# A change to a kernel

A Trainium2 kernel in raw Bass. Each change is traced through the code before it is run; then its result is given, and at the end why.

## The inputs

From the reference program:

~~~python
kernel_name = 'mk_cond_resid_d2_seqx_r2_25264b'
_drawn_inputs = setup_inputs
def setup_inputs(seed: int=0):
    np.random.seed(seed)
    _w = jnp.asarray
    def _rec_inputs():
        import jax
        import jax.numpy as jnp
        _rk = jax.random.key(seed)
        x = -7.109e-05 + 0.9999 * jax.random.normal(jax.random.fold_in(_rk, 1), (32, 512, 512), jnp.float32)
        _lenS = 512 - jax.random.randint(jax.random.fold_in(_rk, 7), (32,), 0, max(1, 512 // 4) + 1, jnp.int32)
        _lenS2 = 512 - jax.random.randint(jax.random.fold_in(_rk, 8), (32,), 0, max(1, 512 // 4) + 1, jnp.int32)
        itok_B_0_8 = jax.random.randint(jax.random.fold_in(_rk, 11), (32,), 0, 9, jnp.int32)
        itok_B_0_30 = jax.random.randint(jax.random.fold_in(_rk, 12), (32,), 0, 31, jnp.int32)
        return (x, itok_B_0_8, itok_B_0_30)
    x, itok_B_0_8, itok_B_0_30 = _rec_inputs()
    def _L0_cond_setup():
        import jax, jax.numpy as jnp
        import numpy as np
        LN_EPS = 1e-05
        key = jax.random.key(seed)
        ks = jax.random.split(key, 8)
        B, S, H, A, L = (32, 1024, 512, 128, 10)
        return {'hidden_states': jax.random.normal(ks[0], (B, S, H), dtype=jnp.float32), 'language_ids': jax.random.randint(ks[1], (B,), 0, L, dtype=jnp.int64), 'W1': jax.random.normal(ks[2], (L, H, A), dtype=jnp.float32) * (1.0 / np.sqrt(H)), 'b1': jnp.zeros((L, A), dtype=jnp.float32), 'W2': jax.random.normal(ks[3], (L, A, H), dtype=jnp.float32) * (1.0 / np.sqrt(A)), 'b2': jnp.zeros((L, H), dtype=jnp.float32), 'gamma': jnp.ones((L, H), dtype=jnp.float32), 'beta': jnp.zeros((L, H), dtype=jnp.float32)}
    _L0_cond_all = _L0_cond_setup()
    _L0_cond_in = {k: v for k, v in _L0_cond_all.items() if k in ('W1', 'b1', 'W2', 'b2', 'gamma', 'beta')}
    del _L0_cond_all
    def _L1_cond_setup():
        import jax, jax.numpy as jnp
        import numpy as np
        C, I, O = (32, 512, 512)
        B, T = (64, 256)
        key = jax.random.key(seed)
        kx, kc, kw, kb = jax.random.split(key, 4)
        x = jax.random.normal(kx, (B, T, I), dtype=jnp.float32)
        cat_ids = jax.random.randint(kc, (B,), 0, C)
        W = 0.02 * jax.random.normal(kw, (C, I, O), dtype=jnp.float32)
        b = jnp.zeros((C, O), dtype=jnp.float32)
        return {'x': x, 'cat_ids': cat_ids, 'W': W, 'b': b}
    _L1_cond_all = _L1_cond_setup()
    _L1_cond_in = {k: v for k, v in _L1_cond_all.items() if k in ('W', 'b')}
    del _L1_cond_all
    return {'x': x, 'itok_B_0_8': itok_B_0_8, 'itok_B_0_30': itok_B_0_30, 'L0_cond_W1': _L0_cond_in['W1'], 'L0_cond_b1': _L0_cond_in['b1'], 'L0_cond_W2': _L0_cond_in['W2'], 'L0_cond_b2': _L0_cond_in['b2'], 'L0_cond_gamma': _L0_cond_in['gamma'], 'L0_cond_beta': _L0_cond_in['beta'], 'L1_cond_W': _L1_cond_in['W'], 'L1_cond_b': _L1_cond_in['b']}
def setup_inputs(seed=0):
    import zlib
    import numpy as np
    out = dict(_drawn_inputs(seed))
    spreads = {'L0_cond_b1': (0.0, 0.1),
     'L0_cond_b2': (0.0, 0.1),
     'L0_cond_gamma': (1.0, 0.2),
     'L0_cond_beta': (0.0, 0.1),
     'L1_cond_b': (0.0, 0.1)}
    factors = {}
    for name, (base, spread) in spreads.items():
        noise = np.random.default_rng([zlib.crc32(name.encode()), seed]).standard_normal(out[name].shape)
        drawn = base * np.exp(spread * noise) if base else spread * noise
        out[name] = jnp.asarray(drawn.astype(out[name].dtype))
    for name, factor in factors.items():
        out[name] = (out[name] * factor).astype(out[name].dtype)
    return out
~~~

## The kernel

This version passes the check below. Parts that the changes do not touch are left out, as marked.

~~~python
import concourse.bass as bass
from concourse import mybir
from contextlib import ExitStack
ROUND = 6
class Step:
    def __init__(self, h, p):
        self.h, self.p = h, p
        self.b, self.x = p % 2, p % 3
    def sample(self, back):
        return ROUND * self.h + (self.p - back)
    def pairs(self, back):
        return ROUND // 2 * self.h + (self.p - back) // 2
    def thirds(self, back):
        return ROUND // 3 * self.h + (self.p - back) // 3
    def count(self, per, back, more):
        return (ROUND * per) * self.h + (per * (self.p - back) + more)
    def since(self, k):
        return ROUND * self.h + self.p >= k if isinstance(self.h, int) else k <= 2 + ROUND
    def last(self, s):
        return isinstance(self.h, int) and ROUND * self.h + self.p == s
def adapter_then_conditional_linear(nc, x, lang_ids, cat_ids, W1, b1, W2, b2, gamma, beta, W, b, out):
    F32 = mybir.dt.float32
    F32R = mybir.dt.float32r
    I32 = mybir.dt.int32
    ALU = mybir.AluOpType
    ACT = mybir.ActivationFunctionType
    S, T, H = x.shape
    L, _, A = W1.shape
    G = W.shape[0]
    P = 128
    NT = T // P
    NC = H // P
    NP = 2 * NC + 1
    NS = 4
    EPS = 1e-5
    assert A == P and NT == 4 and NC == 4 and S % ROUND == 2 and S > 2 * ROUND
    NQ, SQ = 4, 32
    NB = T // SQ
# ... lines 39 to 43 left out
    def quad(n):
        return slice(n * SQ, (n + 1) * SQ)
    ctx = ExitStack()
    with ctx:
        def sb(name, shape, dt=F32):
            return ctx.enter_context(nc.sbuf_tensor(name, shape, dt))
        def bank(name):
            return ctx.enter_context(nc.psum_tensor(name, [P, 512], F32))
        def sem(name):
            return ctx.enter_context(nc.semaphore(name))
        x_tok = [sb(f"x_tok{i}", [P, NT, H]) for i in range(2)]
        w1_raw = [sb(f"w1_raw{i}", [P, NC, A]) for i in range(2)]
# ... lines 56 to 59 left out
        params = [sb(f"params{i}", [P, NP]) for i in range(3)]
        x_quad = [sb(f"x_quad{i}", [P, NB, NC * SQ]) for i in range(2)]
        xT = [sb(f"xT{i}", [P, NC, T]) for i in range(3)]
# ... lines 63 to 68 left out
        hT_hi = sb("hT_hi", [P, T], F32R)
        hT_lo = sb("hT_lo", [P, T], F32R)
# ... lines 71 to 89 left out
        zeros = y[:, 0, 0:P]
        param_table = sb("param_table", [P, L, NP])
        y_bank = [bank(f"y_bank{i}") for i in range(2)]
        n_bank = [bank(f"n_bank{i}") for i in range(2)]
        d_bank = [bank(f"d_bank{i}") for i in range(2)]
        o_bank = [bank(f"o_bank{i}") for i in range(2)]
        neg_mean_copy, var_eps, newton, newton2 = (d_bank[1][:, n * NT:(n + 1) * NT] for n in range(4))
        def b2_of(k):
            return b_bc[1] if k.since(1) and not k.since(2) else b2_bc
        def first_xT_bank(c):
            return [*n_bank, *o_bank][c]
        def x2_tile(t):
            return out_half[t // 2][:, t % 2, :]
        def third_xT_bank(c):
            return [d_bank[0], *o_bank, n_bank[0]][c]
        table_bank = y_bank[1]
        def norm_bank(k, c):
            return y_bank[c - 2] if c >= 2 and not k.since(2) else n_bank[c % 2]
        def by_chunk(k):
            return k.since(3) and not k.last(S)
        def up_bank(k):
            return n_bank[1] if k.since(1) and not k.since(2) else d_bank[0]
        def last_columns(half):
            return slice(half * H // 2, (half + 1) * H // 2)
        def last_bank(half):
            return [o_bank[1], n_bank[0]][half]
        def down_bank(t):
            return [d_bank[1], *y_bank, d_bank[0]][t]
        lang_in = sem("lang_in")
        cat_in = sem("cat_in")
        rows_in = sem("rows_in")
        first_x_in = [sem(f"first_x_in{t}") for t in range(NT - 1)]
        first_b1_in = [sem(f"first_b1_in{i}") for i in range(2)]
        xq_in = [sem(f"xq_in{i}") for i in range(2)]
        x2_in = sem("x2_in")
        x_in = [sem(f"x_in{i}") for i in range(2)]
        w1_in = [sem(f"w1_in{i}") for i in range(2)]
        w2_in = [sem(f"w2_in{i}") for i in range(2)]
        b2_in = [sem(f"b2_in{i}") for i in range(2)]
        params_in = [sem(f"params_in{i}") for i in range(3)]
        w_in = [sem(f"w_in{i}") for i in range(2)]
        b_in = [sem(f"b_in{i}") for i in range(2)]
        stored = [sem(f"stored{i}") for i in range(2)]
        table_turned = sem("table_turned")
        first_xT_turned = sem("first_xT_turned")
        up_done = sem("up_done")
        down_done = sem("down_done")
        nT_done = sem("nT_done")
        linear_done = sem("linear_done")
        w2_hi_done = sem("w2_hi_done")
        norm_done = sem("norm_done")
        x1_hi_done = sem("x1_hi_done")
        w_hi_done = sem("w_hi_done")
        relu_done = sem("relu_done")
        h_hi_done = sem("h_hi_done")
        sq_done = sem("sq_done")
        std_done = sem("std_done")
        zeros_done = sem("zeros_done")
        table_done = sem("table_done")
        xT_done = sem("xT_done")
        x1_done = sem("x1_done")
        x1_lo_done = sem("x1_lo_done")
        h_lo_done = sem("h_lo_done")
        y_done = sem("y_done")
        mean_done = sem("mean_done")
        stat_done = sem("stat_done")
        rstd_only_done = sem("rstd_only_done")
        rstd_done = sem("rstd_done")
        out_done = sem("out_done")
        ident_done = sem("ident_done")
        w2_lo_done = sem("w2_lo_done")
        first_w2_lo_done = sem("first_w2_lo_done")
        diag_done = sem("diag_done")
        x_b2_done = sem("x_b2_done")
        w_lo_done = sem("w_lo_done")
        w1_hi_done = sem("w1_hi_done")
        xs_hi_done = sem("xs_hi_done")
        w1_lo_done = sem("w1_lo_done")
        xs_lo_done = sem("xs_lo_done")
        OUT_CREDIT = 2
        STORE_CREDIT = 16
        block = ctx.enter_context(nc.Block())
        @block.sync
        def _(sp):
            def sample_id(which, s, count):
                return sp.value_load(ids[0:1, which, bass.ds(s, 1)], min_val=0, max_val=count - 1)
            def load_x_quads(s, p):
                for n in range(NQ):
                    sp.dma_start(x_quad[p][quad(n), :, :],
                                 x_quads[bass.ds(s, 1), n].rearrange("o j b f -> j (o b) f")
                                 ).then_inc(xq_in[p], 16)
            def load_x(s, p):
                sp.dma_start(x_tok[p][:, :, :], x_rows[bass.ds(s, 1)].rearrange("o p t h -> p (o t) h")
                             ).then_inc(x_in[p], 16)
            def load_w1(lang, p):
                sp.dma_start(w1_raw[p][:, :, :], w1_rows[bass.ds(lang, 1)].rearrange("o p c a -> p (o c) a")
                             ).then_inc(w1_in[p], 16)
            def load_w2(lang, p):
                sp.dma_start(w2_raw[p][:, :], W2[bass.ds(lang, 1)].rearrange("o a h -> (o a) h")
                             ).then_inc(w2_in[p], 16)
            def load_b2(lang, p, dst=b2_bc):
                sp.dma_start(dst[:, :], b2[bass.ds(lang, 1)].to_broadcast([P, H])
                             ).then_inc(b2_in[p], 16)
            def load_params(lang, p):
                sp.dma_start(params[p][:, :], param_table[:, bass.ds(lang, 1), :].rearrange("p o n -> p (o n)")
                             ).then_inc(params_in[p], 16)
            def load_w(g, p):
                sp.dma_start(w_raw[p][:, :, :], w_rows[bass.ds(g, 1)].rearrange("o p c h -> p (o c) h")
                             ).then_inc(w_in[p], 16)
            def load_b(g, p):
                sp.dma_start(b_bc[p][:, :], b[bass.ds(g, 1)].to_broadcast([P, H])).then_inc(b_in[p], 16)
            def store(k, back, half, lo=0, hi=2):
                sp.wait_ge(out_done, k.count(NT, back, 2 * half + hi + OUT_CREDIT))
                dst = out_rows[bass.ds(k.sample(back), 1)].rearrange("o p t h -> p (o t) h")
                sp.dma_start(dst[:, 2 * half + lo:2 * half + hi, :], out_half[half][:, lo:hi, :]
                             ).then_inc(stored[half], 16)
            def step(h, p, quads=True, loads=True, w_load=True, turn=True, linear=True):
                k = Step(h, p)
# ... lines 208 to 240 left out
                if quads:
                    sp.wait_ge(xT_done, k.count(NC, 0, NC))
                    load_x_quads(k.sample(-2), p)
                if w_load and not k.since(2):
# ... lines 245 to 259 left out
            sp.dma_start(params[0][:, 2 * NC:NP], b1[bass.ds(lang0, 1)].rearrange("o a -> a o")
                         ).then_inc(first_b1_in[0], 16)
            load_x(1, 1)
            lang1 = sample_id(0, 1, L)
# ... lines 264 to 268 left out
            sp.dma_start(params[1][:, 2 * NC:NP], b1[bass.ds(lang1, 1)].rearrange("o a -> a o")
                         ).then_inc(first_b1_in[1], 16)
            for half in range(2):
                sp.dma_start(out_half[half][:, :, :], x_rows[2, :, 2 * half:2 * half + 2, :]).then_inc(x2_in, 16)
            sp.wait_ge(table_done, 1)
            for lang, p in ((lang0, 0), (lang1, 1)):
# ... lines 275 to 291 left out
            for half in range(2):
                sp.wait_ge(out_done, last.count(NT, 2, NT + half + OUT_CREDIT))
                sp.dma_start(out_rows[S - 1, :, NT - 1, last_columns(half)], out_half[1][:, 1, last_columns(half)]
                             ).then_inc(stored[1], 16)
# ... lines 296 to 298 left out
        def _(pool):
# ... lines 300 to 307 left out
            def low_w2(p, count):
                pool.wait_ge(w2_hi_done, count)
                pool.tensor_tensor(w2_lo[p][:, :], w2_raw[p][:, :], w2_hi[p][:, :].bitcast(F32),
                                   ALU.subtract).then_inc(w2_lo_done, 1)
            def low_w1(k):
                pool.wait_ge(w1_hi_done, k.count(1, 2, 0))
                pool.tensor_tensor(w1_lo[:, :, :], w1_raw[1 - k.b][:, 0:NS, :], w1_hi[:, :, :].bitcast(F32),
                                   ALU.subtract).then_inc(w1_lo_done, 1)
            def low_xs(k):
                pool.wait_ge(xs_hi_done, k.count(1, 2, 0))
                pool.tensor_tensor(xs_lo[:, :, :], xT[(k.x + 1) % 3][:, 0:NS, :], xs_hi[:, :, :].bitcast(F32),
                                   ALU.subtract).then_inc(xs_lo_done, 1)
            def step(h, p, adapter=True, turn=True, follow=True):
                k = Step(h, p)
                p, q = k.b, 1 - k.b
                def plus_identity():
                    pool.wait_ge(w_in[q], 16 * k.pairs(1) + 16)
                    raw = w_raw[q][:, :, :]
                    blocks = bass.AP(raw.tensor, raw.offset, [[NC * H, P], [H + 1, NC], [NC, P]])
                    pool.tensor_tensor(blocks, blocks,
                                       ident[:, :].rearrange("p (o n) -> p o n", o=1).to_broadcast([P, NC, P]),
                                       ALU.add).then_inc(diag_done, 1)
                def plus_b2(t):
                    if t == 0:
                        pool.wait_ge(x_in[p], 16 * k.pairs(0) + 16)
                        pool.wait_ge(b2_in[p], 16 * k.pairs(0) + 16)
                        if not k.since(2):
                            pool.wait_ge(first_xT_turned, k.count(NC, 0, NC))
                    pool.tensor_tensor(x_tok[p][:, t, :], x_tok[p][:, t, :], b2_of(k)[:, :],
                                       ALU.add).then_inc(x_b2_done, 1)
                def plus_b2_pair(t):
                    if t == 0:
                        if k.last(2):
                            pool.wait_ge(sq_done, NT)
                            pool.wait_ge(x2_in, 32)
                        else:
                            pool.wait_ge(x_in[p], 16 * (k.pairs(0) if p == 0 else k.pairs(-2)))
                        pool.wait_ge(b2_in[p], 16 * k.pairs(0) + 16)
                    pair = x_tok[p][:, t:t + 2, :]
                    pool.tensor_tensor(pair, out_half[t // 2][:, :, :] if k.last(2) else pair, b2_of(k)[:, :].rearrange("p (o h) -> p o h", o=1
                                       ).to_broadcast([P, 2, H]), ALU.add).then_inc(x_b2_done, 2)
                def low_w_pair(c):
                    pool.wait_ge(w_hi_done, k.count(2, 1, c // 2 + 1))
                    pool.tensor_tensor(w_lo[q][:, c:c + 2, :], w_raw[q][:, c:c + 2, :],
                                       w_hi[q][:, c:c + 2, :].bitcast(F32), ALU.subtract).then_inc(w_lo_done, 2)
                def low_w(c):
                    if c % 2 == 0:
                        pool.wait_ge(w_hi_done, k.count(2, 1, c // 2 + 1))
                    pool.tensor_tensor(w_lo[q][:, c, :], w_raw[q][:, c, :],
                                       w_hi[q][:, c, :].bitcast(F32), ALU.subtract).then_inc(w_lo_done, 1)
                if not k.since(2):
                    plus_b2(0)
# ... lines 360 to 401 left out
        def _(act):
            def high_w2(p, pairs, k=None):
                act.wait_ge(w2_in[p], 16 * pairs + 16)
                if k is not None and k.since(1):
                    act.wait_ge(down_done, k.count(NT, 0, 0))
                act.activation(w2_hi[p][:, :], w2_raw[p][:, :], ACT.Copy).then_inc(w2_hi_done, 1)
            def high_w2_of_next(k):
                high_w2(1 - k.b, k.pairs(-1), k)
            def normalise(k, t):
                if t == 0:
                    act.wait_ge(rstd_done, k.count(1, 0, 0))
                    if k.since(2):
                        act.wait_ge(nT_done, k.count(NC, 1, 0))
                dst, src = norm[:, t, :], y[:, t, :]
                if by_chunk(k):
                    dst, src = (dst.rearrange("p (c f) -> p c f", c=NC), src.rearrange("p (f c) -> p c f", c=NC))
                act.activation(dst, src, ACT.Identity, scale=rstd[:, t:t + 1],
                               bias=neg_mean_rstd[:, t:t + 1]).then_inc(norm_done, 1)
            def high_w(k, c):
                q = 1 - k.b
                if c == 0:
                    if k.since(2):
                        act.wait_ge(out_done, k.count(NT, 2, OUT_CREDIT))
                    act.wait_ge(diag_done, k.count(1, 0, 0))
                act.activation(w_hi[q][:, c:c + 2, :], w_raw[q][:, c:c + 2, :], ACT.Copy).then_inc(w_hi_done, 1)
            def high_x1(k, c):
                q = 1 - k.b
                if c == 0:
                    act.wait_ge(params_in[(k.x + 2) % 3], 16 * k.thirds(1) + 16)
                act.wait_ge(x1_done, k.count(NC, 1, c + 1))
                act.activation(x1T_hi[q][:, c, :], norm_bank(k, c)[:, :], ACT.Identity,
                               bias=params[(k.x + 2) % 3][:, NC + c:NC + c + 1]).then_inc(x1_hi_done, 1)
            def relu(k):
                act.wait_ge(up_done, k.count(1, 0, 1))
                if k.since(2):
                    act.wait_ge(params_in[k.x], 16 * k.thirds(0) + 16)
                else:
                    act.wait_ge(first_b1_in[k.b], 16)
                act.activation(up_bank(k)[:, :], up_bank(k)[:, :], ACT.Relu,
                               bias=params[k.x][:, 2 * NC:NP]).then_inc(relu_done, 1)
                act.wait_ge(relu_done, k.count(1, 0, 1))
                act.activation(hT_hi[:, :], up_bank(k)[:, :], ACT.Copy).then_inc(h_hi_done, 1)
            def square(k, t):
                act.wait_ge(y_done, k.count(NT, 0, t + 1))
                act.wait_ge(mean_done, k.count(NT, 0, t + 1))
                act.activation(x_tok[k.b][:, t, :], y[:, t, :], ACT.Square, bias=neg_mean[:, t:t + 1],
                               accum_out=sq_sum[:, t:t + 1]).then_inc(sq_done, 1)
            def deviation(k):
                act.wait_ge(sq_done, k.count(NT, 0, NT))
                act.activation(std[:, :], sq_sum[:, :], ACT.Sqrt, scale=1.0 / H,
                               bias=eps[:, 0:1]).then_inc(std_done, 1)
            def high_w1_of_next(k):
                act.wait_ge(w1_in[1 - k.b], 16 * k.pairs(-1) + 16)
                act.activation(w1_hi[:, :, :], w1_raw[1 - k.b][:, 0:NS, :], ACT.Copy).then_inc(w1_hi_done, 1)
            def high_xs_of_next(k):
                act.wait_ge(xT_done, k.count(NC, 0, NC + NS))
                act.activation(xs_hi[:, :, :], xT[(k.x + 1) % 3][:, 0:NS, :], ACT.Copy).then_inc(xs_hi_done, 1)
            def step(h, p, adapter=True, follow=True):
                k = Step(h, p)
                for t in range(NT):
                    normalise(k, t)
                if k.last(2):
                    high_w2_of_next(Step(0, 1))
                    relu(k)
                elif follow and not k.last(3):
                    high_w2_of_next(k)
                high_w(k, 0)
                high_w(k, 2)
                if adapter and not k.last(2):
                    relu(k)
                if k.last(3):
                    high_w2_of_next(k)
                high_x1(k, 0)
                high_x1(k, 1)
                if follow and k.since(3):
                    high_w1_of_next(k)
                    high_xs_of_next(k)
                if adapter:
                    for t in range(NT):
                        square(k, t)
                    deviation(k)
                high_x1(k, 2)
                high_x1(k, 3)
                if k.last(2):
# ... lines 486 to 489 left out
            act.activation(spare[:, 3:4], eps[:, 0:1], ACT.Sqrt)
            k0, k1 = Step(0, 0), Step(0, 1)
            def copy_first_xT(p, c):
                act.wait_ge(first_xT_turned, NC * p + c + 1)
                act.activation(xT[p][:, c, :], first_xT_bank(c)[:, :], ACT.Copy).then_inc(xT_done, 1)
            for c in range(NC):
                copy_first_xT(0, c)
            high_w2(0, 0)
            relu(k0)
            for c in range(NC):
                copy_first_xT(1, c)
            high_w2(1, 0)
            for t in range(NT):
                square(k0, t)
            deviation(k0)
            relu(k1)
            for t in range(NT):
                normalise(k1, t)
            high_w(k1, 0)
            high_w(k1, 2)
            square(k1, 0)
            square(k1, 1)
            high_x1(k1, 0)
            high_x1(k1, 1)
            square(k1, 2)
            square(k1, 3)
            deviation(k1)
            high_x1(k1, 2)
            high_x1(k1, 3)
            for p in range(2, 2 + ROUND):
                step(0, p)
# ... lines 521 to 523 left out
            for p in range(2, 2 + ROUND):
                step(S // ROUND - 1, p, follow=S - ROUND + p - 1 < S)
            step(S // ROUND, 2, adapter=False, follow=False)
        @block.vector
        def _(dve):
            STATS = 5
            dve.memset(zeros, 0.0).then_inc(zeros_done, 1)
            dve.memset(spare[:, 0:1], 0.0).then_inc(out_done, OUT_CREDIT)
            for half in range(2):
                dve.memset(spare[:, 1 + half:2 + half], 0.0).then_inc(stored[half], STORE_CREDIT)
            def copy_table():
                dve.wait_ge(table_turned, 1)
                dve.tensor_copy(param_table[:, :, :], table_bank[:, 0:NP * L].rearrange("p (n l) -> p l n", l=L)
                                ).then_inc(table_done, 1)
            def turn_next_x(k, c):
                if c == 0:
                    dve.wait_ge(xq_in[1 - k.b], 16 * NQ * (k.pairs(1) if k.b else k.pairs(-1)))
                dve.transpose(xT[(k.x + 1) % 3][:, c, :].rearrange("p (b j) -> p b j", j=SQ),
                              x_quad[1 - k.b][:, :, c::NC]).then_inc(xT_done, 1)
            def low_h(k):
                dve.wait_ge(h_hi_done, k.count(1, 0, 1))
                dve.tensor_tensor(hT_lo[:, :], up_bank(k)[:, :], hT_hi[:, :].bitcast(F32),
                                  ALU.subtract).then_inc(h_lo_done, 1)
            def y_tile(k, t):
                dve.wait_ge(down_done, k.count(NT, 0, t + 1))
                dve.wait_ge(x_b2_done, k.count(NT, 0, t + 1))
                if k.since(1) and not k.since(2):
                    dve.wait_ge(norm_done, t + 1)
                dve.scalar_tensor_tensor(y[:, t, :], down_bank(t)[:, :], 1.0, x_tok[k.b][:, t, :],
                                         ALU.mult, ALU.add, accum_out=y_sum[:, t:t + 1]
                                         ).then_inc(y_done, 1)
            def mean(k, t):
                dve.wait_ge(y_done, k.count(NT, 0, t + 1))
                dve.tensor_scalar(neg_mean[:, t:t + 1], y_sum[:, t:t + 1], -1.0 / H, None, ALU.mult
                                  ).then_inc(mean_done, 1)
            def y_pair(k, i):
                if i == 0 and k.since(2):
                    dve.wait_ge(norm_done, k.count(NT, 0, 0))
                y_tile(k, 2 * i)
                y_tile(k, 2 * i + 1)
                mean(k, 2 * i)
                mean(k, 2 * i + 1)
            def variance(k):
                dve.tensor_scalar(neg_mean_copy, y_sum[:, :], -1.0 / H, None, ALU.mult).then_inc(stat_done, 1)
                dve.wait_ge(sq_done, k.count(NT, 0, NT))
                dve.tensor_scalar(var_eps, sq_sum[:, :], 1.0 / H, EPS, ALU.mult, ALU.add).then_inc(stat_done, 1)
            def inverse_deviation(k):
                dve.wait_ge(std_done, k.count(1, 0, 1))
                dve.reciprocal(r0[:, :], std[:, :]).then_inc(stat_done, 1)
                dve.wait_ge(stat_done, k.count(STATS, 0, 3))
                dve.scalar_tensor_tensor(newton, r0[:, :], -0.5, var_eps, ALU.mult, ALU.mult).then_inc(stat_done, 1)
                dve.wait_ge(stat_done, k.count(STATS, 0, 4))
                dve.tensor_tensor(newton2, newton, r0[:, :], ALU.mult).then_inc(stat_done, 1)
                dve.wait_ge(stat_done, k.count(STATS, 0, 5))
                dve.scalar_tensor_tensor(rstd[:, :], newton2, 1.5, r0[:, :], ALU.add, ALU.mult
                                         ).then_inc(rstd_only_done, 1)
                dve.wait_ge(rstd_only_done, k.count(1, 0, 1))
                dve.tensor_tensor(neg_mean_rstd[:, :], neg_mean_copy, rstd[:, :], ALU.mult
                                         ).then_inc(rstd_done, 1)
            def x1(k, c):
                q = 1 - k.b
                if c == 0:
                    dve.wait_ge(params_in[(k.x + 2) % 3], 16 * k.thirds(1) + 16)
                dve.wait_ge(nT_done, k.count(NC, 1, c + 1))
                dve.scalar_tensor_tensor(norm_bank(k, c)[:, :], norm_bank(k, c)[:, :], params[(k.x + 2) % 3][:, c:c + 1],
                                         xT[(k.x + 2) % 3][:, c, :], ALU.mult, ALU.add).then_inc(x1_done, 1)
            def low_x1(k, c):
                q = 1 - k.b
                dve.wait_ge(x1_hi_done, k.count(NC, 1, c + 1))
                dve.scalar_tensor_tensor(x1T_lo[q][:, c, :], norm_bank(k, c)[:, :],
                                         params[(k.x + 2) % 3][:, NC + c:NC + c + 1], x1T_hi[q][:, c, :].bitcast(F32),
                                         ALU.add, ALU.subtract).then_inc(x1_lo_done, 1)
            def output(k, t):
                dve.wait_ge(linear_done, k.count(NT, 2, t + 1))
                if t == 0:
                    dve.wait_ge(b_in[k.b], 16 * k.pairs(2) + 16)
                if t % 2 == 0:
                    if k.last(2):
                        dve.wait_ge(x_b2_done, 2 * NT + t + 2)
                    dve.wait_ge(stored[t // 2], k.count(16, 2, STORE_CREDIT))
                dve.tensor_tensor(out_half[t // 2][:, t % 2, :], o_bank[t % 2][:, :], b_bc[k.b][:, :],
                                  ALU.add).then_inc(out_done, 1)
            def step(h, p, adapter=True, follow=True):
                k = Step(h, p)
                if k.last(2):
                    turn_next_x(k, 0)
                    turn_next_x(k, 1)
                    output(k, 0)
                    output(k, 1)
                    low_h(k)
                    x1(k, 0)
                else:
                    if follow:
                        turn_next_x(k, 0)
                        turn_next_x(k, 1)
                    output(k, 0)
                    output(k, 1)
                    if follow:
                        turn_next_x(k, 2)
                        turn_next_x(k, 3)
                    if k.last(3):
                        low_h(k)
                    x1(k, 0)
                x1(k, 1)
                if adapter and not k.last(2) and not k.last(3):
                    low_h(k)
                low_x1(k, 0)
                low_x1(k, 1)
                output(k, 2)
                if adapter:
                    y_pair(k, 0)
                    y_pair(k, 1)
                x1(k, 2)
                x1(k, 3)
                if k.last(2):
                    output(k, 3)
                if adapter:
                    variance(k)
                    inverse_deviation(k)
                    if not k.last(2):
                        output(k, 3)
                low_x1(k, 2)
                low_x1(k, 3)
                if not adapter:
                    output(k, 3)
                if k.last(2):
                    turn_next_x(k, 2)
                    turn_next_x(k, 3)
            def copy_third_xT(c):
                dve.wait_ge(first_xT_turned, 2 * NC + c + 1)
                dve.tensor_copy(xT[2][:, c, :], third_xT_bank(c)[:, :]).then_inc(xT_done, 1)
            k0, k1 = Step(0, 0), Step(0, 1)
            dve.wait_ge(w2_hi_done, 1)
            dve.tensor_tensor(w2_lo[0][:, :], w2_raw[0][:, :], w2_hi[0][:, :].bitcast(F32), ALU.subtract
                              ).then_inc(first_w2_lo_done, 1)
            copy_table()
            low_h(k0)
            for t in range(NT):
                y_tile(k0, t)
                mean(k0, t)
            variance(k0)
            inverse_deviation(k0)
            copy_third_xT(0)
            low_h(k1)
            for c in range(1, NC):
                copy_third_xT(c)
            y_pair(k1, 0)
            y_pair(k1, 1)
            x1(k1, 0)
            x1(k1, 1)
            low_x1(k1, 0)
            low_x1(k1, 1)
            x1(k1, 2)
            x1(k1, 3)
            variance(k1)
            inverse_deviation(k1)
            low_x1(k1, 2)
            low_x1(k1, 3)
            for p in range(2, 2 + ROUND):
                step(0, p)
# ... lines 684 to 686 left out
            for p in range(2, 2 + ROUND):
                step(S // ROUND - 1, p, follow=S - ROUND + p - 1 < S)
            step(S // ROUND, 2, adapter=False, follow=False)
            k = Step(S // ROUND, 3)
            for t in range(NT - 1):
                output(k, t)
            for half in range(2):
                dve.wait_ge(linear_done, k.count(NT, 2, NT + half))
                dve.tensor_tensor(out_half[1][:, 1, last_columns(half)], last_bank(half)[:, 0:H // 2],
                                  b_bc[k.b][:, last_columns(half)], ALU.add).then_inc(out_done, 1)
        @block.tensor
        def _(pe):
            def split_product(acc, lhs_hi, lhs_lo, rhs_hi, rhs_lo, first, last):
                pe.matmul(acc, lhs_hi, rhs_hi, start=first, stop=False)
                pe.matmul(acc, lhs_hi, rhs_lo, start=False, stop=False)
                return pe.matmul(acc, lhs_lo, rhs_hi, start=False, stop=last)
            def keep_clock(count, idle_bank=n_bank[1]):
                for _ in range(count):
                    pe.matmul(idle_bank[:, 0:P], zeros, zeros, start=True, stop=True)
            def turn_norm(k, c):
                if c == 0:
                    pe.wait_ge(norm_done, k.count(NT, 0, 0))
                if k.since(2) and (c >= 2 or k.last(2)):
                    pe.wait_ge(x1_lo_done, k.count(NC, 1, c - 1))
                elif c >= 2:
                    pe.wait_ge(y_done, NT + c)
                for t in range(NT):
                    ins = pe.transpose(norm_bank(k, c)[:, t * P:(t + 1) * P],
                                       norm[:, t, c * P:(c + 1) * P] if by_chunk(k) else norm[:, t, c::NC],
                                       ident[:, :])
                ins.then_inc(nT_done, 1)
            def up_in_float32(k, first, end):
                if first == 0:
                    pe.wait_ge(w1_in[k.b], 16 * k.pairs(0) + 16)
                    if k.since(2):
                        pe.wait_ge(y_done, k.count(NT, 0, 0))
                for c in range(first, end):
                    pe.wait_ge(xT_done, k.count(NC, 0, c + 1))
                    ins = pe.matmul(up_bank(k)[:, :], w1_raw[k.b][:, c, :], xT[k.x][:, c, :],
                                    start=c == 0, stop=c == NC - 1)
                if end == NC:
                    ins.then_inc(up_done, 1)
            def up(k):
                acc = up_bank(k)[:, :]
                pe.wait_ge(y_done, k.count(NT, 0, 0))
                pe.wait_ge(xs_lo_done, k.count(1, 4, 1))
                for c in range(NS):
                    ins = split_product(acc, w1_hi[:, c, :], w1_lo[:, c, :], xs_hi[:, c, :], xs_lo[:, c, :],
                                        c == 0, c == NS - 1)
                ins.then_inc(up_done, 1)
            def down(k):
                pe.wait_ge(h_lo_done, k.count(1, 0, 1))
                if k.since(1):
                    pe.wait_ge(w2_lo_done, k.count(1, 0, 0))
                else:
                    pe.wait_ge(first_w2_lo_done, 1)
                for t in range(NT):
                    if k.last(0) and t == 2:
                        pe.wait_ge(table_done, 1)
                    if k.last(1) and t == NT - 1:
                        pe.wait_ge(xT_done, 2 * NC + 1)
                    tokens = slice(t * P, (t + 1) * P)
                    split_product(down_bank(t)[:, :], hT_hi[:, tokens], hT_lo[:, tokens],
                                  w2_hi[k.b][:, :], w2_lo[k.b][:, :], True, True).then_inc(down_done, 1)
            def linear_tile(k, t):
                p = k.b
                pe.wait_ge(out_done, k.count(NT, 2, t - 1 + OUT_CREDIT))
                tokens = slice(t * P, (t + 1) * P)
                for c in range(NC):
                    if t == 0:
                        if c % 2 == 0:
                            pe.wait_ge(w_lo_done, k.count(NC, 2, c + 2))
                        pe.wait_ge(x1_lo_done, k.count(NC, 2, c + 1))
                    ins = split_product(o_bank[t % 2][:, :], x1T_hi[p][:, c, tokens], x1T_lo[p][:, c, tokens],
                                        w_hi[p][:, c, :], w_lo[p][:, c, :], c == 0, c == NC - 1)
                ins.then_inc(linear_done, 1)
            def first_linear_pair(k):
                for t in range(2):
                    pe.wait_ge(out_done, k.count(NT, 2, t - 1 + OUT_CREDIT))
                for c in range(NC):
                    pe.wait_ge(w_lo_done, k.count(NC, 2, c + 1))
                    pe.wait_ge(x1_lo_done, k.count(NC, 2, c + 1))
                    for t in range(2):
                        tokens = slice(t * P, (t + 1) * P)
                        ins = split_product(o_bank[t][:, :], x1T_hi[k.b][:, c, tokens], x1T_lo[k.b][:, c, tokens],
                                            w_hi[k.b][:, c, :], w_lo[k.b][:, c, :], c == 0, c == NC - 1)
                        if c == NC - 1:
                            ins.then_inc(linear_done, 1)
            def linear_pair(k):
                for half in range(2):
                    for t in range(2):
                        if half == 0:
                            pe.wait_ge(out_done, k.count(NT, 2, t - 1 + OUT_CREDIT))
                        tokens = slice(t * P, (t + 1) * P)
                        for c in (2 * half, 2 * half + 1):
                            if t == 0:
                                if c % 2 == 0:
                                    pe.wait_ge(w_lo_done, k.count(NC, 2, c + 2))
                                pe.wait_ge(x1_lo_done, k.count(NC, 2, c + 1))
                            ins = split_product(o_bank[t][:, :], x1T_hi[k.b][:, c, tokens], x1T_lo[k.b][:, c, tokens],
                                                w_hi[k.b][:, c, :], w_lo[k.b][:, c, :], c == 0, c == NC - 1)
                        if half == 1:
                            ins.then_inc(linear_done, 1)
            def step(h, p):
                k = Step(h, p)
# ... lines 792 to 807 left out
            def turn_first_x():
                for n, t in enumerate((1, 0, 3, 2)):
                    pe.wait_ge(first_x_in[t] if t < NT - 1 else x_in[0], 16)
                    for c in range(NC):
                        ins = pe.transpose(first_xT_bank(c)[:, t * P:(t + 1) * P], x_tok[0][:, t, c::NC], ident[:, :])
                        if n == NT - 1:
                            ins.then_inc(first_xT_turned, 1)
            def turn_table(first, end):
                for n in range(first, end):
                    rows = param_rows[:, n // NC, n % NC::NC] if n < 2 * NC else param_rows[:, 2, 0:A]
                    ins = pe.transpose(table_bank[:, n * L:(n + 1) * L], rows, ident[0:L, 0:L])
                if end == NP:
                    ins.then_inc(table_turned, 1)
            def turn_second_x(c):
                if c == 0:
                    pe.wait_ge(x_in[1], 16)
                pe.wait_ge(xT_done, c + 1)
                for t in range(NT):
                    ins = pe.transpose(first_xT_bank(c)[:, t * P:(t + 1) * P], x_tok[1][:, t, c::NC], ident[:, :])
                ins.then_inc(first_xT_turned, 1)
            def turn_third_x(c):
                if c == 0:
                    pe.wait_ge(x2_in, 32)
                    pe.wait_ge(y_done, NT)
                for t in range(NT):
                    ins = pe.transpose(third_xT_bank(c)[:, t * P:(t + 1) * P], out_half[t // 2][:, t % 2, c::NC], ident[:, :])
                ins.then_inc(first_xT_turned, 1)
            pe.wait_ge(zeros_done, 1)
            keep_clock(6, y_bank[1])
            pe.wait_ge(ident_done, 3)
            turn_first_x()
            pe.wait_ge(rows_in, 48)
            turn_table(0, NC)
            up_in_float32(k0, 0, NC)
            turn_table(NC, NP)
            for c in range(NC):
                turn_second_x(c)
            down(k0)
            pe.wait_ge(xT_done, 2 * NC)
            up_in_float32(k1, 0, NC)
            for c in range(NC):
                turn_third_x(c)
            down(k1)
            pe.wait_ge(xT_done, 3 * NC)
            for c in range(NC):
                turn_norm(k1, c)
            up_in_float32(Step(0, 2), 0, NC)
            for p in range(2, 2 + ROUND):
                step(0, p)
            with pe.Fori(1, S // ROUND) as h:
                for p in range(2, 2 + ROUND):
                    step(h, p)
            k = Step(S // ROUND, 2)
            linear_pair(k)
            turn_norm(k, 0)
# ... lines 863 to 870 left out
            pe.wait_ge(out_done, k.count(NT, 2, NT - 2 + OUT_CREDIT))
            tokens = slice((NT - 1) * P, NT * P)
            for half in range(2):
                for c in range(NC):
                    ins = split_product(last_bank(half)[:, 0:H // 2],
                                        x1T_hi[k.b][:, c, tokens], x1T_lo[k.b][:, c, tokens],
                                        w_hi[k.b][:, c, last_columns(half)], w_lo[k.b][:, c, last_columns(half)],
                                        c == 0, c == NC - 1)
                ins.then_inc(linear_done, 1)
_INS = ["x", "itok_B_0_8", "itok_B_0_30", "L0_cond_W1", "L0_cond_b1", "L0_cond_W2", "L0_cond_b2",
        "L0_cond_gamma", "L0_cond_beta", "L1_cond_W", "L1_cond_b"]
def kernel(**inputs):
# ... lines 883 to 888 left out
    for name in _INS:
        a = _np.ascontiguousarray(inputs[name])
        arrays[f"in_{name}"] = a
        args.append(nc.dram_tensor(f"in_{name}", a.shape, _mybir.dt.from_np(a.dtype), kind="ExternalInput").ap())
    shape = inputs["x"].shape
    args.append(nc.dram_tensor("out", shape, _mybir.dt.float32, kind="ExternalOutput").ap())
# ... lines 895 to 898 left out
~~~

## The check

Each version is built for the chip and then run in the instruction-level simulator with its race detector on. The run must end, and the outputs must be finite and agree with the reference within bounds. A version can fail by a data race, a semaphore race, a deadlock, NaN or inf, wrong values, a read of memory that it has not written, or a refusal by the build. The simulator fills memory that was never written with NaN and refuses most reads of bytes that still belong to an earlier tile.

## Change 1, to the kernel above

~~~diff
--- before.py
+++ after.py
@@ -108,7 +108,11 @@
         def by_chunk(k):
             return k.since(3) and not k.last(S)
         def up_bank(k):
-            return n_bank[1] if k.since(1) and not k.since(2) else d_bank[0]
+            return d_bank[0]
+        def half_up_bank(half):
+            return [n_bank[1], y_bank[1]][half]
+        def half_tokens(half):
+            return slice(half * T // 2, (half + 1) * T // 2)
         def last_columns(half):
             return slice(half * H // 2, (half + 1) * H // 2)
         def last_bank(half):
@@ -133,6 +137,7 @@
         table_turned = sem("table_turned")
         first_xT_turned = sem("first_xT_turned")
         up_done = sem("up_done")
+        half_up_done = sem("half_up_done")
         down_done = sem("down_done")
         nT_done = sem("nT_done")
         linear_done = sem("linear_done")
@@ -142,6 +147,8 @@
         w_hi_done = sem("w_hi_done")
         relu_done = sem("relu_done")
         h_hi_done = sem("h_hi_done")
+        half_relu_done = sem("half_relu_done")
+        half_h_hi_done = sem("half_h_hi_done")
         sq_done = sem("sq_done")
         std_done = sem("std_done")
         zeros_done = sem("zeros_done")
@@ -150,6 +157,7 @@
         x1_done = sem("x1_done")
         x1_lo_done = sem("x1_lo_done")
         h_lo_done = sem("h_lo_done")
+        half_h_lo_done = sem("half_h_lo_done")
         y_done = sem("y_done")
         mean_done = sem("mean_done")
         stat_done = sem("stat_done")
@@ -441,6 +449,17 @@
                                bias=params[k.x][:, 2 * NC:NP]).then_inc(relu_done, 1)
                 act.wait_ge(relu_done, k.count(1, 0, 1))
                 act.activation(hT_hi[:, :], up_bank(k)[:, :], ACT.Copy).then_inc(h_hi_done, 1)
+            def relu_by_halves(k):
+                act.wait_ge(half_up_done, 1)
+                act.wait_ge(first_b1_in[k.b], 16)
+                first, second = (half_up_bank(half)[:, half_tokens(half)] for half in range(2))
+                act.activation(first, first, ACT.Relu, bias=params[k.x][:, 2 * NC:NP]).then_inc(half_relu_done, 1)
+                act.wait_ge(half_relu_done, 1)
+                act.activation(hT_hi[:, half_tokens(0)], first, ACT.Copy).then_inc(half_h_hi_done, 1)
+                act.wait_ge(up_done, k.count(1, 0, 1))
+                act.activation(second, second, ACT.Relu, bias=params[k.x][:, 2 * NC:NP]).then_inc(relu_done, 1)
+                act.wait_ge(relu_done, k.count(1, 0, 1))
+                act.activation(hT_hi[:, half_tokens(1)], second, ACT.Copy).then_inc(h_hi_done, 1)
             def square(k, t):
                 act.wait_ge(y_done, k.count(NT, 0, t + 1))
                 act.wait_ge(mean_done, k.count(NT, 0, t + 1))
@@ -466,8 +485,10 @@
                 elif follow and not k.last(3):
                     high_w2_of_next(k)
                 high_w(k, 0)
+                if k.last(3):
+                    relu(k)
                 high_w(k, 2)
-                if adapter and not k.last(2):
+                if adapter and not k.last(2) and not k.last(3):
                     relu(k)
                 if k.last(3):
                     high_w2_of_next(k)
@@ -502,7 +523,7 @@
             for t in range(NT):
                 square(k0, t)
             deviation(k0)
-            relu(k1)
+            relu_by_halves(k1)
             for t in range(NT):
                 normalise(k1, t)
             high_w(k1, 0)
@@ -544,6 +565,11 @@
                 dve.wait_ge(h_hi_done, k.count(1, 0, 1))
                 dve.tensor_tensor(hT_lo[:, :], up_bank(k)[:, :], hT_hi[:, :].bitcast(F32),
                                   ALU.subtract).then_inc(h_lo_done, 1)
+            def low_half_h(k, half):
+                tokens = half_tokens(half)
+                dve.wait_ge(h_hi_done if half else half_h_hi_done, k.count(1, 0, 1) if half else 1)
+                dve.tensor_tensor(hT_lo[:, tokens], half_up_bank(half)[:, tokens], hT_hi[:, tokens].bitcast(F32),
+                                  ALU.subtract).then_inc(h_lo_done if half else half_h_lo_done, 1)
             def y_tile(k, t):
                 dve.wait_ge(down_done, k.count(NT, 0, t + 1))
                 dve.wait_ge(x_b2_done, k.count(NT, 0, t + 1))
@@ -635,15 +661,19 @@
                     y_pair(k, 1)
                 x1(k, 2)
                 x1(k, 3)
+                if k.last(2) or k.last(3):
+                    output(k, 3)
                 if k.last(2):
-                    output(k, 3)
+                    low_x1(k, 2)
+                    low_x1(k, 3)
                 if adapter:
                     variance(k)
                     inverse_deviation(k)
-                    if not k.last(2):
+                    if not k.last(2) and not k.last(3):
                         output(k, 3)
-                low_x1(k, 2)
-                low_x1(k, 3)
+                if not k.last(2):
+                    low_x1(k, 2)
+                    low_x1(k, 3)
                 if not adapter:
                     output(k, 3)
                 if k.last(2):
@@ -663,8 +693,9 @@
                 mean(k0, t)
             variance(k0)
             inverse_deviation(k0)
+            low_half_h(k1, 0)
             copy_third_xT(0)
-            low_h(k1)
+            low_half_h(k1, 1)
             for c in range(1, NC):
                 copy_third_xT(c)
             y_pair(k1, 0)
@@ -734,8 +765,21 @@
                     ins = split_product(acc, w1_hi[:, c, :], w1_lo[:, c, :], xs_hi[:, c, :], xs_lo[:, c, :],
                                         c == 0, c == NS - 1)
                 ins.then_inc(up_done, 1)
+            def up_by_halves(k):
+                pe.wait_ge(w1_in[k.b], 16 * k.pairs(0) + 16)
+                pe.wait_ge(xT_done, k.count(NC, 0, NC))
+                for half in range(2):
+                    if half == 1:
+                        pe.wait_ge(y_done, NT - 1)
+                    for c in range(NC):
+                        ins = pe.matmul(half_up_bank(half)[:, half_tokens(half)], w1_raw[k.b][:, c, :],
+                                        xT[k.x][:, c, half_tokens(half)], start=c == 0, stop=c == NC - 1)
+                    ins.then_inc(up_done if half else half_up_done, 1)
             def down(k):
-                pe.wait_ge(h_lo_done, k.count(1, 0, 1))
+                if k.last(1):
+                    pe.wait_ge(half_h_lo_done, 1)
+                else:
+                    pe.wait_ge(h_lo_done, k.count(1, 0, 1))
                 if k.since(1):
                     pe.wait_ge(w2_lo_done, k.count(1, 0, 0))
                 else:
@@ -743,6 +787,8 @@
                 for t in range(NT):
                     if k.last(0) and t == 2:
                         pe.wait_ge(table_done, 1)
+                    if k.last(1) and t == NT // 2:
+                        pe.wait_ge(h_lo_done, k.count(1, 0, 1))
                     if k.last(1) and t == NT - 1:
                         pe.wait_ge(xT_done, 2 * NC + 1)
                     tokens = slice(t * P, (t + 1) * P)
@@ -843,8 +889,7 @@
             for c in range(NC):
                 turn_second_x(c)
             down(k0)
-            pe.wait_ge(xT_done, 2 * NC)
-            up_in_float32(k1, 0, NC)
+            up_by_halves(k1)
             for c in range(NC):
                 turn_third_x(c)
             down(k1)
~~~

### Trace

1. The hunks in order.
- `up_bank` always gives `d_bank[0]`. New `half_up_bank` gives `n_bank[1]` and `y_bank[1]`; new `half_tokens` gives columns 0:256 and 256:512.
- New semaphores: `half_up_done`, `half_relu_done`, `half_h_hi_done`, `half_h_lo_done`.
- ACT: `relu_by_halves(k1)` replaces `relu(k1)`. In step 3, `relu` moves between the two `high_w` calls.
- DVE: `low_half_h` twice around `copy_third_xT(0)`. `output(k, 3)` and `low_x1(2, 3)` move in steps 2 and 3.
- PE: `up_by_halves(k1)` replaces a wait plus `up_in_float32`; `down(k1)` waits by halves.

2. Semaphore counts for k1 = Step(0,1). `k.count(1,0,1)` = 6·0 + 1 + 1 = 2. `up_done`: k0 gives 1, half 1 gives 2. `relu_done` and `h_hi_done`: k0 gives 1, the second half gives 2. `h_lo_done`: k0 1, then 2. Later counts are unchanged, since each still rises once per sample. The new semaphores rise once to 1 and are awaited at 1, with a single increment each.

3. PE `up_by_halves`: `w1_in[1]` ≥ 16·pairs(0)+16 = 16·(1//2 = 0)+16 = 16. `xT_done` ≥ count(4,0,4) = 8, the old 2·NC. Does half 0 write `n_bank[1]` while something reads it? `first_xT_bank(1)` is `n_bank[1]`; its reader is `copy_first_xT(1,1)`, the sixth `xT_done`, covered by 8. Half 0 then owns the bank.

4. Half 1 writes `y_bank[1]`, columns 256:512. Earlier users whose data another engine reads: the table (`table_bank`), read by `copy_table`, and `down_bank(2)` of k0, read by `y_tile(k0, 2)`. `down_bank` = [d_bank[1], y_bank[0], y_bank[1], d_bank[0]], so t = 2 is `y_bank[1]`. The wait `y_done ≥ NT-1 = 3` covers y_tile 0, 1, 2 of k0 on one queue with increments on the instructions in order. That closes the write. `copy_table` precedes through `table_done` in `down(k0)`.

5. Does the old order rely on more? In `turn_third_x`, c=0 waits `y_done ≥ NT`, then writes `d_bank[0]` (read by y_tile(k0,3), fourth). `third_xT_bank` = d_bank[0], o_bank[0], o_bank[1], n_bank[0]. None is `n_bank[1]` or `y_bank[1]`. The o_banks were read by copies of xT[1], at 8. n_bank[0] likewise. These are closed.

6. `variance(k0)` uses `d_bank[1]` columns 0:16 for statistics through `inverse_deviation`. `down(k1)` t=0 writes `d_bank[1]`. Formerly `h_lo_done ≥ 2`, following `inverse_deviation(k0)` in DVE order, protected it. Now `half_h_lo_done ≥ 1` comes from `low_half_h(k1,0)`, which also stands after `inverse_deviation(k0)`. The DVE queue is strict FIFO, and `half_h_lo_done` rises after the last statistic reader issued earlier. Closed in the same manner.

7. `down(k1)` t=0,1 write `d_bank[1]` and `y_bank[0]`. `y_bank[0]` is free: y_tile(k0,1) is done. t=2 writes `y_bank[1]`, where the second half of up lives; readers are ACT relu/copy and `low_half_h(k1,1)`. The wait `h_lo_done ≥ 2` at t == 2 precedes. t=3 writes `d_bank[0]`, read by `copy_third_xT(0)`, `xT_done ≥ 9`. Closed. Does hT_lo's first half suffice for t=0,1? Tokens 0:256, yes. `hT_hi` first half likewise, ordered through DVE.

8. `hT_hi`/`hT_lo` overwrite against `down(k0)` reads. ACT's write of `hT_hi` half 0 follows `half_up_done`, posted by a PE matmul issued after `down(k0)`; matmuls complete in order. `deviation(k0)` also precedes. `hT_lo` by DVE follows `half_h_hi_done`. Closed.

9. Bank collisions. During half 1 of up, PE writes `y_bank[1]` while ACT works on `n_bank[1]`: different banks. Could DVE read `y_bank[1]`? y_tile 2 is done. `low_half_h(k1,0)` reads `n_bank[1]`. ACT's second-half ops wait `up_done` ≥ 2. Does ACT's `second` Copy overlap DVE's read of the same bank? DVE waits `h_hi_done` ≥ 2, after the copy. Half 0: DVE waits `half_h_hi_done`, while ACT moves to `y_bank[1]`. Clean.

10. `n_bank[1]` next writer: `turn_norm(k1,1)`, c=1 with norm_bank n_bank[1]. Formerly guarded by `down(k1)`'s `h_lo_done`. Now the PE order still passes both half waits. `xT_done ≥ 12` too. For c=2, k1: norm_bank = y_bank[0], wait `y_done ≥ 6`, y_tile 1 of k1; c=3: y_bank[1], ≥ 7. Closed.

11. Deadlock over the preamble. PE: half 0 needs xT[1]; half 1 needs y_done 3. DVE y_tile(k0) needs down(k0), before it on PE. ACT: copies, `high_w2(1,0)`, squares of k0, deviation, then `relu_by_halves`. DVE `low_half_h(k1,0)` needs only ACT half 0. `copy_third_xT(0)` needs `turn_third_x(0)` with `y_done` ≥ 4 and `x2_in`; PE reaches it without relu. `low_half_h(1)` needs ACT second relu, needing half 1. `down(k1)` t=3 needs xT_done 9. No cycle.

12. Is `last(1)` true only for h=0, p=1? `isinstance(h, int)` guards loops. `up_bank` for k1 now d_bank[0] is used by no k1 caller. `zeros` and `y` are untouched.

13. Step 3's ACT order: `high_w(k,0)`, `relu`, `high_w(k,2)`. `relu` needs up of sample 3; its PE position lies in left-out `step`. For k=3, `high_w(k,0)` waits `diag_done`. `relu` waits `up_done ≥ 4`. Can up(3) depend on `high_w(3,2)`? linear tiles in step 3 use `w_lo_done` count(4,2,·), i.e. sample 1, from step 2. `turn_norm(3)` c≥2 waits `x1_lo_done` of sample 2, which needs `high_x1(3,0)`, after relu in old order too. So any up dependency on `high_w(3,2)` could come only through Pool `low_w`, whose consumer is step 4. The old DVE `low_h(3)` already stands before x1.

14. relu(3) bank `d_bank[0]` unchanged. `hT_hi` rewrite against `down(2)`: PE order. Good.

15. DVE `output(k,3)` moved earlier in step 3: before `variance`. It waits `linear_done ≥ 4·(3-2)+4 = 8`. Step 2 already did so. Could linear tile 3 of step 3 be issued on PE after something needing `rstd_done(3)`? `rstd_done(3)` feeds ACT step 4; `norm` consumers are step 4. `square` and `deviation` of ACT precede nothing PE uses within step 3 except `high_x1(2,3)`, feeding x1_hi; these follow `deviation`, which needs only y_done. PE tile 3 precondition `out_done` for tile 1 only. If PE waits `x1_lo_done` of c=2 before tile 3, it would hang: `low_x1(3,2)` comes after `output(3)`, but in the old order `output(k,3)` also preceded `low_x1(k,2)`. Unchanged.

16. Step 2: `low_x1(2,2..3)` moved before `variance`. It needs `high_x1(2,2)`, which follows ACT `deviation(2)`, needing `sq_done` from y pairs: done earlier on DVE. Statistics of `variance` write `var_eps` in `d_bank[1]`; ACT `deviation` reads sq_sum, not that. No cycle. `y_bank[0]` use by norm_bank(2, c≥2)? since(2) gives n_bank. `d_bank[1]` is unaffected.

17. `low_x1(2,…)` writes `x1T_lo[1]`, earlier readers linear of sample −1: none. Its early release permits PE's later work: `turn_norm` in step 3 and `linear` of sample 1, which wait `norm_done` or own counts. `norm_bank` n_bank reuse waits `x1_lo_done`. Nothing there consumed `rstd` silently: `down(3)` writing `d_bank[1]` requires `h_lo_done ≥ 4`, from `low_h(3)` in DVE step 3, after `inverse_deviation(2)`. Closed.

18. Operands: matmuls 256 columns fp32 into one bank, start per bank; half 1 of up clears bits in y_bank[1] only. All legal. Left-out `step` lines limit step 13. The riskiest access is half 1 into `y_bank[1]`, closed by `pe.wait_ge(y_done, NT - 1)`. A pass is forecast.

Verdict before the run: it passes the check (chance of passing: 85 in 100).

### Result

The version passed the check.

## Why change 1 passed

A near version failed with a data race:

~~~text
PsumBankConflict: PSUM bank conflict (core 0): DVE READ(n_bank1) and the earlier Activation WRITE(n_bank1) both use PSUM bank 3, partitions 0-31, and nothing orders them: the earlier instruction is Activation instruction #23 and engine DVE is only synchronized with Activation instructions through #22.
Prior Instruction I-2184 : ACT Activation out=[dt.float32@n_bank1_set+256:[[512, 128], [1, 256]]] in=[dt.float32@n_bank1_set+256:[[512, 128], [1, 256]], dt.float32@params1_set+8:[[9, 128], [1, 1]], 1, 0] func=ActivationFunctionType.Relu  update:S[relu_done]++1
[cut]
~~~

From that version to this one (the hunks that bear on the fault; 3 others are left out):

~~~diff
--- before.py
+++ after.py
@@ -109,5 +109,7 @@
             return k.since(3) and not k.last(S)
         def up_bank(k):
-            return n_bank[1] if k.since(1) and not k.since(2) else d_bank[0]
+            return d_bank[0]
+        def half_up_bank(half):
+            return [n_bank[1], y_bank[1]][half]
         def half_tokens(half):
             return slice(half * T // 2, (half + 1) * T // 2)
@@ -448,10 +451,11 @@
                 act.activation(hT_hi[:, :], up_bank(k)[:, :], ACT.Copy).then_inc(h_hi_done, 1)
             def relu_by_halves(k):
-                act.wait_ge(up_done, k.count(1, 0, 1))
+                act.wait_ge(half_up_done, 1)
                 act.wait_ge(first_b1_in[k.b], 16)
-                first, second = up_bank(k)[:, half_tokens(0)], up_bank(k)[:, half_tokens(1)]
+                first, second = (half_up_bank(half)[:, half_tokens(half)] for half in range(2))
                 act.activation(first, first, ACT.Relu, bias=params[k.x][:, 2 * NC:NP]).then_inc(half_relu_done, 1)
                 act.wait_ge(half_relu_done, 1)
                 act.activation(hT_hi[:, half_tokens(0)], first, ACT.Copy).then_inc(half_h_hi_done, 1)
+                act.wait_ge(up_done, k.count(1, 0, 1))
                 act.activation(second, second, ACT.Relu, bias=params[k.x][:, 2 * NC:NP]).then_inc(relu_done, 1)
                 act.wait_ge(relu_done, k.count(1, 0, 1))
@@ -565,5 +569,5 @@
                 tokens = half_tokens(half)
                 dve.wait_ge(h_hi_done if half else half_h_hi_done, k.count(1, 0, 1) if half else 1)
-                dve.tensor_tensor(hT_lo[:, tokens], up_bank(k)[:, tokens], hT_hi[:, tokens].bitcast(F32),
+                dve.tensor_tensor(hT_lo[:, tokens], half_up_bank(half)[:, tokens], hT_hi[:, tokens].bitcast(F32),
                                   ALU.subtract).then_inc(h_lo_done if half else half_h_lo_done, 1)
             def y_tile(k, t):
@@ -763,4 +766,14 @@
                                         c == 0, c == NS - 1)
                 ins.then_inc(up_done, 1)
+            def up_by_halves(k):
+                pe.wait_ge(w1_in[k.b], 16 * k.pairs(0) + 16)
+                pe.wait_ge(xT_done, k.count(NC, 0, NC))
+                for half in range(2):
+                    if half == 1:
+                        pe.wait_ge(y_done, NT - 1)
+                    for c in range(NC):
+                        ins = pe.matmul(half_up_bank(half)[:, half_tokens(half)], w1_raw[k.b][:, c, :],
+                                        xT[k.x][:, c, half_tokens(half)], start=c == 0, stop=c == NC - 1)
+                    ins.then_inc(up_done if half else half_up_done, 1)
             def down(k):
                 if k.last(1):
~~~

The easiest place to break is ACT working on the second half while DVE `low_half_h(k1, 0)` reads the first. `return [n_bank[1], y_bank[1]][half]` keeps them apart: after `half_h_hi_done`, ACT's remaining Relu and Copy touch `y_bank[1]`, and DVE joins that bank only at `h_hi_done` ≥ 2.

In the near version both halves lay in `up_bank(k)`, which is `n_bank[1]` for k1. The message's write is the second Relu: n_bank1 at +256, `update:S[relu_done]++1`, Activation #23. DVE was synchronized only through #22, likely the first Copy, which increments `half_h_hi_done`. The DVE read is cut off in the message but is likely `low_half_h(k1, 0)`. Disjoint columns do not help: the message names bank 3, partitions 0-31, and the Trainium skill's PSUM page says two engines must not touch one bank and quadrant at once, whatever the address. On a chip that page predicts `PSUM_COLLISION`; not run.

The second bank needs its own guard. `pe.wait_ge(y_done, NT - 1)` holds half 1 until `y_tile(k0, 2)`, reader of `down_bank(2)` = `y_bank[1]`, is done. `h_lo_done` at `t == NT // 2` holds `down(k1)` tile 2 off it.

The trace in hindsight. The forecast was right. Step 9 decided it: it asks about bank sharing, sends ACT to `y_bank[1]` while DVE reads `n_bank[1]`, and orders the second half by `h_hi_done` ≥ 2. Step 18 ranked another access riskiest, half 1's write into `y_bank[1]`; its guard in step 4 recounts correctly, since the third `y_done` belongs to `y_tile(k0, 2)`.

Recounted: `xT_done` 8 with n_bank[1]'s copy sixth, `h_lo_done` 2 for k1 and 4 for sample 3, `linear_done` 8, `y_done` 6 and 7. Two clauses are too broad, though no conclusion falls with them. Step 15 says `deviation` needs only `y_done`, but it waits for `sq_done`, and `square` waits for `mean_done` as well as `y_done`; both of those come from `y_pair`, which DVE issues earlier. Step 17 says reuse of `n_bank` waits for `x1_lo_done`, but after step 2 the printed `turn_norm` has that wait only for `c >= 2`.

Steps 13, 14, 15 and 17 rested partly on the left-out PE `step`, where the place of `up`, `down` and the linear tiles is not printed. The pass settles those doubts for the simulator only.

To carry over. When one engine's PSUM work is split so that another engine can start on the first half, check that the halves lie in different banks, because disjoint columns of one bank still conflict. Then check that each newly used bank's previous reader is waited for.
